# Filler matmuls on the TensorEngine through the first four steps of the mixer pipeline, with the constants wait moved ahead of them

A Trainium2 kernel in raw Bass, reviewed for correctness before it was run.

## The reference

~~~python
import numpy as np
import jax
import jax.numpy as jnp
def _softmax(x, axis=-1):
    return jax.nn.softmax(x, axis=axis)
def _gelu(x):
    return jax.nn.gelu(x, approximate=True)
def _silu(x):
    return jax.nn.silu(x)
def _sigmoid(x):
    return jax.nn.sigmoid(x)
def _layernorm(x, axis=-1, eps=1e-05):
    m = jnp.mean(x, axis=axis, keepdims=True)
    v = jnp.var(x, axis=axis, keepdims=True)
    return (x - m) / jnp.sqrt(v + eps)
def _scatter_add(tgt, idx, src, axis=0):
    return tgt.at[idx].add(src)
def _segment_sum(src, seg, n):
    return jax.ops.segment_sum(src, seg, n)
kernel_name = 'mk_vit_tower_cls_d1_tok_img1024_r4_9b51c9'
def setup_inputs(seed: int=0):
    np.random.seed(seed)
    _w = jnp.asarray
    def _rec_inputs():
        import jax
        import jax.numpy as jnp
        _rk = jax.random.key(seed)
        x = 7.22013e-05 + 1.00017 * jax.random.normal(jax.random.fold_in(_rk, 1), (16, 64, 256, 4), jnp.float32)
        cls_tok = 0.02 * jax.random.normal(jax.random.fold_in(_rk, 5), (1, 1, 256), jnp.float32)
        return (x, cls_tok)
    x, cls_tok = _rec_inputs()
    def _L0_tok_setup():
        import jax, jax.numpy as jnp
        import numpy as np
        B, F, L, H, D = (8, 64, 256, 4, 64)
        MODEL = H * F
        WIN = 128
        def _local_mask():
            m = np.ones((L, L), dtype=bool)
            m = np.tril(m, WIN - 1)
            m = np.triu(m, -(WIN - 1))
            return jnp.asarray(m)
        def _flatten(y):
            n = y.shape[0]
            return y.transpose(0, 2, 3, 1).reshape(n, L, -1)
        key = jax.random.key(seed)
        ks = jax.random.split(key, 12)
        s = lambda n: 1.0 / np.sqrt(n)
        xav = np.sqrt(6.0 / (L + L))
        return {'x': jax.random.normal(ks[0], (B, F, L, H), jnp.float32), 'Wq_w': jax.random.normal(ks[1], (D, F), jnp.float32) * s(F), 'Wq_b': jnp.zeros((D,), jnp.float32), 'Wk_w': jax.random.normal(ks[2], (D, F), jnp.float32) * s(F), 'Wk_b': jnp.zeros((D,), jnp.float32), 'Wv_w': jax.random.normal(ks[3], (D, F), jnp.float32) * s(F), 'Wv_b': jnp.zeros((D,), jnp.float32), 'w_bias': jax.random.uniform(ks[4], (L, L), jnp.float32, -xav, xav), 'out_w': jax.random.normal(ks[5], (H * D, MODEL), jnp.float32) * s(H * D), 'out_b': jnp.zeros((MODEL,), jnp.float32), 'ln_g': jnp.ones((MODEL,), jnp.float32), 'ln_b': jnp.zeros((MODEL,), jnp.float32), 'local_mask': _local_mask()}
    _L0_tok_all = _L0_tok_setup()
    _L0_tok_in = {k: v for k, v in _L0_tok_all.items() if k in ('Wq_w', 'Wq_b', 'Wk_w', 'Wk_b', 'Wv_w', 'Wv_b', 'w_bias', 'out_w', 'out_b', 'ln_g', 'ln_b', 'local_mask')}
    del _L0_tok_all
    def _L0_attn_setup():
        import jax, jax.numpy as jnp
        import numpy as np
        D_MODEL = 256
        D_STATE = 256
        BATCH = 4
        SEQ = 1024
        def _linear_init(key, fan_in, fan_out):
            k1, k2 = jax.random.split(key)
            bound = 1.0 / np.sqrt(fan_in)
            W = jax.random.uniform(k1, (fan_in, fan_out), minval=-bound, maxval=bound, dtype=jnp.float32)
            b = jax.random.uniform(k2, (fan_out,), minval=-bound, maxval=bound, dtype=jnp.float32)
            return (W, b)
        key = jax.random.key(seed)
        ks = jax.random.split(key, 6)
        x = jax.random.normal(ks[0], (BATCH, SEQ, D_MODEL), dtype=jnp.float32)
        W_in, b_in = _linear_init(ks[1], D_MODEL, D_STATE)
        W_r, b_r = _linear_init(ks[2], D_MODEL, D_STATE)
        W_i, b_i = _linear_init(ks[3], D_MODEL, D_STATE)
        W_out, b_out = _linear_init(ks[4], D_STATE, D_MODEL)
        log_a = jax.random.uniform(ks[5], (D_STATE,), minval=-4.0, maxval=-1.0, dtype=jnp.float32)
        return {'x': x, 'W_in': W_in, 'b_in': b_in, 'W_r': W_r, 'b_r': b_r, 'W_i': W_i, 'b_i': b_i, 'W_out': W_out, 'b_out': b_out, 'log_a': log_a}
    _L0_attn_all = _L0_attn_setup()
    _L0_attn_in = {k: v for k, v in _L0_attn_all.items() if k in ('W_in', 'b_in', 'W_r', 'b_r', 'W_i', 'b_i', 'W_out', 'b_out', 'log_a')}
    del _L0_attn_all
    def _L0_ffn_setup():
        import jax, jax.numpy as jnp
        import numpy as np
        import math
        N_EMBD = 256
        HIDDEN = 4 * N_EMBD
        N_EXPERTS = 8
        TOP_K = 2
        B, T = (4, 512)
        def new_gelu(x):
            c = math.sqrt(2.0 / math.pi)
            return 0.5 * x * (1.0 + jnp.tanh(c * (x + 0.044715 * x * x * x)))
        def _moe_forward(x, Wfc_s, bfc_s, Wproj_s, bproj_s, Wr, Wfc, bfc, Wproj, bproj):
            Bb, Tt, C = x.shape
            xf = x.reshape(Bb * Tt, C)
            N = Bb * Tt
            shared = new_gelu(xf @ Wfc_s + bfc_s) @ Wproj_s + bproj_s
            logits = xf @ Wr
            probs = jax.nn.softmax(logits, axis=-1)
            topk_p, topk_i = jax.lax.top_k(probs, TOP_K)
            topk_p = topk_p / jnp.sum(topk_p, axis=-1, keepdims=True)
            gate = jnp.zeros((N, N_EXPERTS), dtype=xf.dtype)
            gate = gate.at[jnp.arange(N)[:, None], topk_i].add(topk_p)
            routed = jnp.zeros_like(xf)
            for e in range(N_EXPERTS):
                h = new_gelu(xf @ Wfc[e] + bfc[e]) @ Wproj[e] + bproj[e]
                routed = routed + h * gate[:, e:e + 1]
            return (shared + routed).reshape(Bb, Tt, C)
        key = jax.random.key(seed)
        ks = jax.random.split(key, 10)
        s = 0.02
        return {'x': jax.random.normal(ks[0], (B, T, N_EMBD), dtype=jnp.float32), 'Wfc_s': jax.random.normal(ks[1], (N_EMBD, HIDDEN), dtype=jnp.float32) * s, 'bfc_s': jnp.zeros((HIDDEN,), dtype=jnp.float32), 'Wproj_s': jax.random.normal(ks[2], (HIDDEN, N_EMBD), dtype=jnp.float32) * s, 'bproj_s': jnp.zeros((N_EMBD,), dtype=jnp.float32), 'Wr': jax.random.normal(ks[3], (N_EMBD, N_EXPERTS), dtype=jnp.float32) * s, 'Wfc': jax.random.normal(ks[4], (N_EXPERTS, N_EMBD, HIDDEN), dtype=jnp.float32) * s, 'bfc': jnp.zeros((N_EXPERTS, HIDDEN), dtype=jnp.float32), 'Wproj': jax.random.normal(ks[5], (N_EXPERTS, HIDDEN, N_EMBD), dtype=jnp.float32) * s, 'bproj': jnp.zeros((N_EXPERTS, N_EMBD), dtype=jnp.float32)}
    _L0_ffn_all = _L0_ffn_setup()
    _L0_ffn_in = {k: v for k, v in _L0_ffn_all.items() if k in ('Wfc_s', 'bfc_s', 'Wproj_s', 'bproj_s', 'Wr', 'Wfc', 'bfc', 'Wproj', 'bproj')}
    del _L0_ffn_all
    return {'x': x, 'cls_tok': cls_tok, 'L0_tok_Wq_w': _L0_tok_in['Wq_w'], 'L0_tok_Wq_b': _L0_tok_in['Wq_b'], 'L0_tok_Wk_w': _L0_tok_in['Wk_w'], 'L0_tok_Wk_b': _L0_tok_in['Wk_b'], 'L0_tok_Wv_w': _L0_tok_in['Wv_w'], 'L0_tok_Wv_b': _L0_tok_in['Wv_b'], 'L0_tok_w_bias': _L0_tok_in['w_bias'], 'L0_tok_out_w': _L0_tok_in['out_w'], 'L0_tok_out_b': _L0_tok_in['out_b'], 'L0_tok_ln_g': _L0_tok_in['ln_g'], 'L0_tok_ln_b': _L0_tok_in['ln_b'], 'L0_tok_local_mask': _L0_tok_in['local_mask'], 'L0_attn_W_in': _L0_attn_in['W_in'], 'L0_attn_b_in': _L0_attn_in['b_in'], 'L0_attn_W_r': _L0_attn_in['W_r'], 'L0_attn_b_r': _L0_attn_in['b_r'], 'L0_attn_W_i': _L0_attn_in['W_i'], 'L0_attn_b_i': _L0_attn_in['b_i'], 'L0_attn_W_out': _L0_attn_in['W_out'], 'L0_attn_b_out': _L0_attn_in['b_out'], 'L0_attn_log_a': _L0_attn_in['log_a'], 'L0_ffn_Wfc_s': _L0_ffn_in['Wfc_s'], 'L0_ffn_bfc_s': _L0_ffn_in['bfc_s'], 'L0_ffn_Wproj_s': _L0_ffn_in['Wproj_s'], 'L0_ffn_bproj_s': _L0_ffn_in['bproj_s'], 'L0_ffn_Wr': _L0_ffn_in['Wr'], 'L0_ffn_Wfc': _L0_ffn_in['Wfc'], 'L0_ffn_bfc': _L0_ffn_in['bfc'], 'L0_ffn_Wproj': _L0_ffn_in['Wproj'], 'L0_ffn_bproj': _L0_ffn_in['bproj']}
def reference(x, cls_tok, L0_tok_Wq_w, L0_tok_Wq_b, L0_tok_Wk_w, L0_tok_Wk_b, L0_tok_Wv_w, L0_tok_Wv_b, L0_tok_w_bias, L0_tok_out_w, L0_tok_out_b, L0_tok_ln_g, L0_tok_ln_b, L0_tok_local_mask, L0_attn_W_in, L0_attn_b_in, L0_attn_W_r, L0_attn_b_r, L0_attn_W_i, L0_attn_b_i, L0_attn_W_out, L0_attn_b_out, L0_attn_log_a, L0_ffn_Wfc_s, L0_ffn_bfc_s, L0_ffn_Wproj_s, L0_ffn_bproj_s, L0_ffn_Wr, L0_ffn_Wfc, L0_ffn_bfc, L0_ffn_Wproj, L0_ffn_bproj):
    import jax
    import jax.numpy as jnp
    def _L0_tok_ref(x, Wq_w, Wq_b, Wk_w, Wk_b, Wv_w, Wv_b, w_bias, out_w, out_b, ln_g, ln_b, local_mask):
        import jax, jax.numpy as jnp
        import numpy as np
        B, F, L, H, D = (8, 64, 256, 4, 64)
        MODEL = H * F
        WIN = 128
        def _local_mask():
            m = np.ones((L, L), dtype=bool)
            m = np.tril(m, WIN - 1)
            m = np.triu(m, -(WIN - 1))
            return jnp.asarray(m)
        def _flatten(y):
            n = y.shape[0]
            return y.transpose(0, 2, 3, 1).reshape(n, L, -1)
        def proj(w, b):
            y = jnp.einsum('nclh,dc->ndlh', x, w) + b[None, :, None, None]
            return _flatten(y)
        q = proj(Wq_w, Wq_b)
        k = proj(Wk_w, Wk_b)
        v = proj(Wv_w, Wv_b)
        wb = w_bias * local_mask.astype(w_bias.dtype)
        ew = jnp.exp(wb)
        ek = jnp.exp(k)
        num = jnp.einsum('ts,nsd->ntd', ew, ek * v)
        den = jnp.einsum('ts,nsd->ntd', ew, ek)
        y = jax.nn.sigmoid(q) * num / den
        h = y @ out_w + out_b + _flatten(x)
        mu = jnp.mean(h, axis=-1, keepdims=True)
        var = jnp.mean(jnp.square(h - mu), axis=-1, keepdims=True)
        return (h - mu) * jax.lax.rsqrt(var + 1e-05) * ln_g + ln_b
    def _L0_attn_ref(x, W_in, b_in, W_r, b_r, W_i, b_i, W_out, b_out, log_a):
        import jax, jax.numpy as jnp
        import numpy as np
        D_MODEL = 256
        D_STATE = 256
        BATCH = 4
        SEQ = 1024
        def _linear_init(key, fan_in, fan_out):
            k1, k2 = jax.random.split(key)
            bound = 1.0 / np.sqrt(fan_in)
            W = jax.random.uniform(k1, (fan_in, fan_out), minval=-bound, maxval=bound, dtype=jnp.float32)
            b = jax.random.uniform(k2, (fan_out,), minval=-bound, maxval=bound, dtype=jnp.float32)
            return (W, b)
        input_projected = jnp.einsum('bsd,de->bse', x, W_in) + b_in
        r_gate = jax.nn.sigmoid(jnp.einsum('bsd,de->bse', x, W_r) + b_r)
        i_gate = jax.nn.sigmoid(jnp.einsum('bsd,de->bse', x, W_i) + b_i)
        a = jax.nn.sigmoid(log_a)
        a_t = a * r_gate
        gated_input = i_gate * input_projected
        b_t = (1.0 - a_t) * gated_input
        def step(h, ab):
            a_s, b_s = ab
            h = a_s * h + b_s
            return (h, h)
        h0 = jnp.zeros((x.shape[0], a_t.shape[-1]), dtype=x.dtype)
        _, hs = jax.lax.scan(step, h0, (jnp.swapaxes(a_t, 0, 1), jnp.swapaxes(b_t, 0, 1)))
        output = jnp.swapaxes(hs, 0, 1)
        return jnp.einsum('bsn,nd->bsd', output, W_out) + b_out
    def _L0_ffn_ref(x, Wfc_s, bfc_s, Wproj_s, bproj_s, Wr, Wfc, bfc, Wproj, bproj):
        import jax, jax.numpy as jnp
        import numpy as np
        import math
        N_EMBD = 256
        HIDDEN = 4 * N_EMBD
        N_EXPERTS = 8
        TOP_K = 2
        B, T = (4, 512)
        def new_gelu(x):
            c = math.sqrt(2.0 / math.pi)
            return 0.5 * x * (1.0 + jnp.tanh(c * (x + 0.044715 * x * x * x)))
        def _moe_forward(x, Wfc_s, bfc_s, Wproj_s, bproj_s, Wr, Wfc, bfc, Wproj, bproj):
            Bb, Tt, C = x.shape
            xf = x.reshape(Bb * Tt, C)
            N = Bb * Tt
            shared = new_gelu(xf @ Wfc_s + bfc_s) @ Wproj_s + bproj_s
            logits = xf @ Wr
            probs = jax.nn.softmax(logits, axis=-1)
            topk_p, topk_i = jax.lax.top_k(probs, TOP_K)
            topk_p = topk_p / jnp.sum(topk_p, axis=-1, keepdims=True)
            gate = jnp.zeros((N, N_EXPERTS), dtype=xf.dtype)
            gate = gate.at[jnp.arange(N)[:, None], topk_i].add(topk_p)
            routed = jnp.zeros_like(xf)
            for e in range(N_EXPERTS):
                h = new_gelu(xf @ Wfc[e] + bfc[e]) @ Wproj[e] + bproj[e]
                routed = routed + h * gate[:, e:e + 1]
            return (shared + routed).reshape(Bb, Tt, C)
        return _moe_forward(x, Wfc_s, bfc_s, Wproj_s, bproj_s, Wr, Wfc, bfc, Wproj, bproj)
    h = _L0_tok_ref(x, L0_tok_Wq_w, L0_tok_Wq_b, L0_tok_Wk_w, L0_tok_Wk_b, L0_tok_Wv_w, L0_tok_Wv_b, L0_tok_w_bias, L0_tok_out_w, L0_tok_out_b, L0_tok_ln_g, L0_tok_ln_b, L0_tok_local_mask)
    h = jnp.concatenate([jnp.broadcast_to(cls_tok, (h.shape[0], 1, h.shape[2])), h], axis=1)
    h = h + _L0_attn_ref(_layernorm(h, axis=-1), L0_attn_W_in, L0_attn_b_in, L0_attn_W_r, L0_attn_b_r, L0_attn_W_i, L0_attn_b_i, L0_attn_W_out, L0_attn_b_out, L0_attn_log_a)
    h = h + _L0_ffn_ref(_layernorm(h, axis=-1), L0_ffn_Wfc_s, L0_ffn_bfc_s, L0_ffn_Wproj_s, L0_ffn_bproj_s, L0_ffn_Wr, L0_ffn_Wfc, L0_ffn_bfc, L0_ffn_Wproj, L0_ffn_bproj)
    return h
_drawn_inputs = setup_inputs
def setup_inputs(seed=0):
    import zlib
    import numpy as np
    out = dict(_drawn_inputs(seed))
    spreads = {'L0_tok_Wq_b': (0.0, 0.8),
     'L0_tok_Wk_b': (0.0, 2.0),
     'L0_tok_Wv_b': (0.0, 0.1),
     'L0_tok_out_b': (0.0, 0.1),
     'L0_tok_ln_g': (1.0, 0.2),
     'L0_tok_ln_b': (0.0, 0.1),
     'L0_ffn_bfc_s': (0.0, 0.1),
     'L0_ffn_bproj_s': (0.0, 0.1),
     'L0_ffn_bfc': (0.0, 0.338),
     'L0_ffn_bproj': (0.0, 0.1)}
    factors = {'cls_tok': 17.888,
     'L0_tok_w_bias': 8.0,
     'L0_attn_b_in': 4.507,
     'L0_attn_W_r': 64.0,
     'L0_attn_b_r': 64.0,
     'L0_attn_b_i': 8.0,
     'L0_attn_log_a': 39.216}
    for name, (base, spread) in spreads.items():
        noise = np.random.default_rng([zlib.crc32(name.encode()), seed]).standard_normal(out[name].shape)
        drawn = base * np.exp(spread * noise) if base else spread * noise
        out[name] = jnp.asarray(drawn.astype(out[name].dtype))
    for name, factor in factors.items():
        out[name] = (out[name] * factor).astype(out[name].dtype)
    return out
~~~

## The kernel before

This version passed the check below.

Parts that the change does not touch are left out, as marked.

~~~python
import concourse.bass as bass
from concourse import mybir
from contextlib import ExitStack
def vit_tower(nc, x, cls_tok, w_proj, bias_t, mask_t, out_w, ln_g, ln_b, w_in, w_r, w_i,
              w_out, b_in, b_r, b_i, b_out, log_a, w_route, fc_w, fc_b, pj_w, pj_b, out):
    F32, F32R, I32, U32, U8 = (mybir.dt.float32, mybir.dt.float32r, mybir.dt.int32,
                               mybir.dt.uint32, mybir.dt.uint8)
    ALU, ACT, AX = mybir.AluOpType, mybir.ActivationFunctionType, mybir.AxisListType
    P = 128
    NIMG, C, LH = x.shape
    H = w_proj.shape[1]
    L = LH // H
    D = C
    M = H * D
    LT, FT = L // P, M // P
    KA = C + 1
    NE = w_route.shape[1]
    HID = fc_w.shape[2]
    HT = HID // P
    BLK = L
    TOK = NIMG * L + 1
    SEQ = L + 1
    CLS_ROW = NIMG * SEQ
    TAIL_ROW = CLS_ROW + 1
    LIST_BLKS = (TOK + BLK - 1) // BLK + 1
    LIST = LIST_BLKS * BLK
    DUMP = NE * LIST
    SBLK = NIMG + 1
    MIN_BLKS = 2
    MAX_BLK = 2 * TOK // BLK + MIN_BLKS * NE
    FIRST_E, GATE_DIFF, GATE2, OUT_ROW = M, M + 1, M + 2, M + 3
    W = M + 4
    EPS = 1e-5
    BIG = 3e38
    v_rows = nc.dram_tensor("v_rows", (DUMP + 2 * P, W), F32, kind="Internal").ap()
    ctx = ExitStack()
    with ctx:
        memory = ctx
        def sb(name, shape, dt=F32):
            return memory.enter_context(nc.sbuf_tensor(name, shape, dt))
        def sem(name):
            return ctx.enter_context(nc.semaphore(name))
        def ps(name, shape):
            return ctx.enter_context(nc.psum_tensor(name, shape, F32))
        ident = sb("ident", [P, P])
        ones_pp = sb("ones_pp", [P, P])
        before = sb("before", [P, P])
        minus_half = sb("minus_half", [P, 2])
        eps = sb("eps", [P, 2])
        carrier = {k: sb(f"carrier_{k}", [1, 1]) for k in
                   ("dve", "end", "count", "pool", "start", "y", "set", "stage", "w", "wh")}
        iota_i = sb("iota_i", [P, NE], I32)
        iota_m = sb("iota_m", [P, NE])
# ... lines 54 to 70 left out
        G_SLOTS = 4
        g_act = sb("g_act", [P, G_SLOTS, BLK])
        GH = sb("GH", [P, HT, BLK], F32R)
        GL = sb("GL", [P, HT, BLK], F32R)
        XH = [sb(f"xh{i}", [P, FT, BLK], F32R) for i in range(2)]
        XL = [sb(f"xl{i}", [P, FT, BLK], F32R) for i in range(2)]
# ... lines 77 to 103 left out
        CXH = sb("CXH", [P, FT, 2], F32R)
        CXL = sb("CXL", [P, FT, 2], F32R)
# ... lines 106 to 128 left out
        X = [sb(f"x{i}", [KA, LH]) for i in range(2)]
        E = sb("E", [P, LT, 2 * M])
        tanh_q = sb("tanh_q", [P, LT, M])
        XR = [sb(f"xr{i}", [P, LT, M]) for i in range(2)]
        rden = sb("rden", [P, LT, M])
        Y = sb("Y", [P, LT, M])
        YT = sb("YT", [P, FT, L])
        H0 = [sb(f"h0_{i}", [P, LT, M]) for i in range(2)]
        H1 = [sb(f"h1_{i}", [P, LT, M]) for i in range(2)]
        U = sb("U", [P, LT, M])
        V = [sb(f"v{i}", [P, LT, W]) for i in range(2)]
        UTH = sb("UTH", [P, FT, L], F32R)
        UTL = sb("UTL", [P, FT, L], F32R)
        TR = sb("TR", [P, FT, L])
        TI = sb("TI", [P, FT, L])
        A = sb("A", [P, FT, L])
        S = sb("S", [P, FT, L])
        HS = sb("HS", [P, FT, L])
# ... lines 147 to 166 left out
        CV = sb("CV", [P, W])
# ... lines 168 to 170 left out
        R = sb("R", [P, 2, W])
# ... lines 172 to 177 left out
        memory = ctx
        ps_proj = ps("ps_proj", [P, H, 256])
        ps_nd = ps("ps_nd", [P, 2, 2 * M])
        ps_t = ps("ps_t", [P, FT, L])
        ps_h = ps("ps_h", [P, LT, M])
        ps_ri = ps("ps_ri", [P, 2, L])
        ps_ip = ps("ps_ip", [P, FT, L])
        ps_lg = ps_ri[:, 0, 0:2 * LT * NE].rearrange("p (t e) -> p t e", e=2 * NE)
        ps_rank = ps_ri[:, 0, 64:64 + LT * NE].rearrange("p (t e) -> p t e", e=NE)
        ps_tot = ps_ri[:, 0, 128:128 + NE]
        fc_loop = [ps_proj[:, 0, :], ps_proj[:, 2, :]]
        y_loop = [ps_nd[:, 0, 0:M], ps_nd[:, 1, 0:M]]
        fc_after = fc_loop + [ps_ri[:, 0, :], ps_ip[:, 0, :]]
        w_loaded, cls_loaded = sem("w_loaded"), sem("cls_loaded")
        proj_loaded, prep_loaded = sem("proj_loaded"), sem("prep_loaded")
        x_loaded = [sem(f"x_loaded{i}") for i in range(2)]
        gate_w_loaded, gate_w_split = sem("gate_w_loaded"), sem("gate_w_split")
        consts, prep, prep_act = sem("consts"), sem("prep"), sem("prep_act")
        ones_in_x, base_stored = sem("ones_in_x"), sem("base_stored")
        proj_ready, exp_done, tq_done = sem("proj_ready"), sem("exp_done"), sem("tq_done")
# ... lines 198 to 238 left out
        DEPTH = 5
        PEEL = DEPTH + DEPTH % 2
# ... lines 241 to 257 left out
        CONSTS = 14
        CLS_MASK, CLS_ROUTE, ROUTE = 16, 28, 16
# ... lines 260 to 274 left out
        W_LOADS = 5
        GATE_W = (w_r, w_i, w_in)
# ... lines 277 to 377 left out
        PARTS = 4
# ... lines 379 to 400 left out
        def mixer_pool(pool):
            pool.memset(minus_half[:], -0.5).then_inc(consts, 1)
            pool.memset(eps[:], EPS).then_inc(consts, 1)
            pool.memset(ones_pp[:], 1.0).then_inc(consts, 1)
            pool.memset(ident[:], 0.0).then_inc(consts, 1)
            pool.memset(zeros[:], 0.0).then_inc(consts, 1)
            pool.memset(tail_rows[:], 0.0).then_inc(consts, 1)
            pool.memset(CV[:], 0.0).then_inc(consts, 1)
            pool.wait_ge(consts, 7)
            pool.affine_select(out=ident[:], in_=ident[:], compare_op=ALU.not_equal, fill=1.0,
                               base=0, pattern=[[-1, P]], channel_multiplier=1).then_inc(consts, 1)
            pool.affine_select(out=before[:], in_=ones_pp[:], compare_op=ALU.is_gt, fill=0.0,
                               base=0, pattern=[[1, P]], channel_multiplier=-1).then_inc(consts, 1)
            pool.iota(iota_i[:], [[1, NE]], base=-NE, channel_multiplier=0).then_inc(consts, 1)
            pool.iota(list_i[:], [[LIST, NE]], base=0, channel_multiplier=0).then_inc(consts, 1)
            pool.iota(block_i[:], [[1, MAX_BLK + 1]], base=0, channel_multiplier=0
                      ).then_inc(consts, 1)
            pool.iota(lines_i[:, 0], [[P, 2]], base=DUMP, channel_multiplier=1)
            pool.iota(lines_i[:, 1], [[P, 2]], base=TAIL_ROW, channel_multiplier=1
                      ).then_inc(consts, 1)
            pool.iota(lines_i[:, 2], [[P, 2]], base=1, channel_multiplier=1).then_inc(consts, 1)
            pool.wait_ge(consts, CONSTS)
            for a in range(2):
                pool.dma_start(out[TAIL_ROW + a * P:TAIL_ROW + (a + 1) * P, :], zeros[:, a, :]
                               ).then_inc(added, 16)
            def cls_inv_std(i, count):
                pool.wait_ge(cls_dve, count)
                pool.tensor_tensor(c_ve[i][:, 0:1], c_mv[i][:, 1:2], eps[0:1, 0:1], ALU.add
                                   ).then_inc(cls_pool, 1)
# ... lines 430 to 515 left out
            expert(NE, 0, *limits(NE), 0)
        def split_product(pe, dst, w, cols, x, width=None):
            parts = [(a, b, k) for a, b in halves for k in range(FT)]
            for q, (a, b, k) in enumerate(parts):
                rhs = x[b][:, k, :] if width is None else x[b][:, k, 0:width]
                last = pe.matmul(dst, w[a][:, k, cols], rhs, start=(q == 0),
                                 stop=(q == len(parts) - 1))
            return last
        def fc(pe, b, i, j, xs, banks):
            if j >= len(banks):
                pe.wait_ge(gelu_done, b * HT + (j - len(banks) + 1))
            split_product(pe, banks[j % len(banks)], (W1H[i], W1L[i]), slice(j * P, (j + 1) * P), xs
                          ).then_inc(fc_ready, 1)
        def project_hidden(pe, b, i, j, banks):
            pe.wait_ge(gl_done, b * HT + (j + 1))
            for a in range(2):
                for q, (g, w) in enumerate(((GH, W2H), (GH, W2L), (GL, W2H))):
                    last = pe.matmul(banks[a], g[:, j, a * P:(a + 1) * P], w[i][:, j, :],
                                     start=(j == 0 and q == 0), stop=(j == HT - 1 and q == 2))
                if j == HT - 1:
                    last.then_inc(y_ps, 1)
        LAG = 3
        def mixer_tensor(pe):
            def columns(row, dst):
                for k in range(FT):
                    for c in range(2):
                        last = pe.matmul(dst[:, 2 * k + c:2 * k + c + 1],
                                         row[0:1, k * P:(k + 1) * P], ones_pp[0:1, 0:1],
                                         start=True, stop=True)
                return last
            def cls_a():
                pe.wait_ge(consts, CONSTS)
                pe.wait_ge(cls_dve, 3)
                columns(c_u, ps_ip[:, 0, :]).then_inc(cls_pe, 1)
                pe.wait_ge(gate_w_split, 6)
                pe.wait_ge(cls_dve, 4)
                for i in range(3):
                    for e in range(FT):
                        dst = ps_ri[:, i // 2, ((i % 2) * FT + e) * 2:((i % 2) * FT + e) * 2 + 2]
                        last = split_product(pe, dst, (gates_h[i], gates_l[i]),
                                             slice(e * P, (e + 1) * P), (c_uh, c_ul))
                last.then_inc(cls_pe, 1)
            def cls_b():
                pe.wait_ge(cls_dve, 7)
                pe.wait_ge(hx_done, 1)
                for k in range(FT):
                    last = pe.matmul(ps_h[0:1, 0, :], c_h[:, k:k + 1], wout_sb[:, k, :],
                                     start=(k == 0), stop=(k == FT - 1))
                last.then_inc(cls_pe, 1)
            def cls_c():
                pe.wait_ge(cls_dve, 10)
                pe.wait_ge(b_done, FT)
                columns(CV, ps_ip[:, 0, :]).then_inc(cls_pe, 1)
                pe.wait_ge(cls_dve, 11)
                pe.wait_ge(prep, 8)
                pe.wait_ge(tanh_done, FT)
                for q, (b, k) in enumerate([(b, k) for b in range(2) for k in range(FT)]):
                    last = pe.matmul(ps_lg[0:2, 0, :], (CXH, CXL)[b][:, k, :], route_hl[:, k, :],
                                     start=(q == 0), stop=(q == 2 * FT - 1))
                last.then_inc(cls_pe, 1)
            def cls_d():
                pe.wait_ge(route_dve, CLS_MASK)
                pe.wait_ge(tanh_done, 2 * FT)
                pe.matmul(ps_tot, ones_r[:], rmask[:, 0, :], start=True, stop=True
                          ).then_inc(cls_pe, 1)
            def head_view(par, lt, h):
                return X[par].rearrange("c (l h) -> c l h", h=H)[:, lt * P:(lt + 1) * P, h]
            def project(n, par, lt):
                pe.wait_ge(x_loaded[par], 8 * (n - par) + 16)
                after(pe, ekv_done, LT * n + lt)
                if lt == 0 and live(n - 5):
                    pe.wait_ge(gelu_done, HT * (n - 4))
                for h in range(H):
                    last = pe.matmul(ps_proj[:, h, :], head_view(par, lt, h), wproj[:, h, :],
                                     start=True, stop=True)
                last.then_inc(proj_ready, 1)
            def transposes(src):
                for lt in range(LT):
                    for f in range(FT):
                        last = pe.transpose(ps_t[:, f, lt * P:(lt + 1) * P],
                                            src[:, lt, f * P:(f + 1) * P], ident[:])
                return last
            def gate_pair(n, e):
                if e == 0:
                    pe.wait_ge(ul_done, n + 1)
                    if live(n - 2):
                        pe.wait_ge(run_ready, n)
                    elif n == 0:
                        pe.wait_ge(cls_dve, 7)
                        pe.wait_ge(cls_act, 2)
                    else:
                        pe.wait_ge(route_dve, 3)
                after(pe, tanh_done, FT * n + e)
                for i in range(2):
                    last = split_product(pe, ps_ri[:, i, :], (gates_h[i], gates_l[i]),
                                         slice(e * P, (e + 1) * P), (UTH, UTL))
                last.then_inc(ri_ready, 1)
            def input_gate(n, e):
                if e == 0:
                    after(pe, b_done, FT * n)
                    if isinstance(n, int) and n == 1:
                        pe.wait_ge(cls_dve, 11)
                split_product(pe, ps_ip[:, e, :], (gates_h[2], gates_l[2]),
                              slice(e * P, (e + 1) * P), (UTH, UTL)).then_inc(ip_ready, 1)
            def transpose_v(n, t, par):
                pe.wait_ge(v_ready, LT * (n + 1))
                pe.wait_ge(yT_sb, at_most(n + 3, NIMG))
                if isinstance(t, int) and t > NIMG:
                    pe.wait_ge(ul_done, NIMG)
                    pe.wait_ge(vl_done, n)
                transposes(V[1 - par]).then_inc(vT_ps, 1)
            def transpose_u(n):
                pe.wait_ge(u_ready, LT * (n + 1))
                after(pe, vl_done, n - 1)
                transposes(U).then_inc(uT_ps, 1)
            def ranks(n):
                pe.wait_ge(mask_done, n + 1)
                for lt in range(LT):
                    for k in range(lt + 1):
                        pe.matmul(ps_rank[:, lt, :], (before_r if k == lt else ones_r)[:],
                                  rmask[:, k, :], start=(k == 0), stop=(k == lt))
                for k in range(LT):
                    last = pe.matmul(ps_tot, ones_r[:], rmask[:, k, :], start=(k == 0),
                                     stop=(k == LT - 1))
                last.then_inc(rank_ready, 1)
            pe.wait_ge(proj_loaded, 16)
            pe.wait_ge(ones_in_x, 2)
            def step(t, par):
                if live(t):
                    project(t, par, 0)
                if live(t - 1):
                    n = t - 1
                    if isinstance(n, int) and n == 0:
                        pe.wait_ge(consts, CONSTS)
                    pe.wait_ge(y_ready, n + 1)
                    after(pe, ul_done, n)
                    transposes(Y).then_inc(yT_ps, 1)
                if live(t - 4):
                    n = t - 4
                    pe.wait_ge(vl_done, n + 1)
                    pe.wait_ge(run_ready, n + 1)
                    pe.wait_ge(tanh_done, at_most(FT * (n + 2), FT * NIMG))
                    for lt in range(LT):
                        for q, (b, k) in enumerate([(b, k) for b in range(2) for k in range(FT)]):
                            last = pe.matmul(ps_lg[:, lt, :],
                                             (XH, XL)[b][par][:, k, lt * P:(lt + 1) * P],
                                             route_hl[:, k, :], start=(q == 0),
                                             stop=(q == 2 * FT - 1))
                    last.then_inc(lg_ready, 1)
                if live(t - 3):
                    n = t - 3
                    pe.wait_ge(scan_done, FT * (n + 1))
                    pe.wait_ge(hx_done, at_most(n + 2, NIMG))
                    for lt in range(LT):
                        for k in range(FT):
                            last = pe.matmul(ps_h[:, lt, :], HS[:, k, lt * P:(lt + 1) * P],
                                             wout_sb[:, k, :], start=(k == 0), stop=(k == FT - 1))
                    last.then_inc(attn_ready, 1)
                if live(t):
                    project(t, par, 1)
                if live(t - 1):
                    n = t - 1
                    if isinstance(n, int) and n == 0:
                        pe.wait_ge(w_loaded, 16 * W_LOADS)
                    pe.wait_ge(yT_sb, n + 1)
                    after(pe, h1_done, n - 1)
                    if isinstance(n, int) and n == 1:
                        pe.wait_ge(cls_row1, 1)
                    for lt in range(LT):
                        for f in range(FT):
                            last = pe.matmul(ps_h[:, lt, :], YT[:, f, lt * P:(lt + 1) * P],
                                             outw_sb[:, f, :], start=(f == 0),
                                             stop=(f == FT - 1))
                        last.then_inc(h_ready, 1)
                if live(t):
                    n = t
                    if isinstance(n, int) and n == 0:
                        pe.wait_ge(prep_act, 1)
                    pe.wait_ge(ekv_done, LT * (n + 1))
                    after(pe, t1_done, LT * n)
                    after(pe, y_done, 2 * (n - 4))
                    for tt in range(LT):
                        for s in range(LT):
                            last = pe.matmul(ps_nd[:, tt, :], ewT[:, s, tt * P:(tt + 1) * P],
                                             E[:, s, :], start=(s == 0), stop=(s == LT - 1))
                        last.then_inc(nd_ready, 1)
                n = t - 4
                for j in range(HT + LAG):
                    if j < HT and live(n):
                        if j == 0 and isinstance(n, int) and n == 0:
                            pe.wait_ge(w_split, 1)
                        if j == 0 and not live(t):
                            pe.wait_ge(gelu_done, HT * n)
                        fc(pe, n, 0, j, (XH[par], XL[par]), fc_loop)
                    if j == 1 and live(n):
                        ranks(n)
                    if j == 3 and live(t - 2):
                        gate_pair(t - 2, 0)
                        input_gate(t - 2, 0)
                    if j == 5 and live(t - 3):
                        transpose_v(t - 3, t, par)
                    if j == 6 and live(t - 2):
                        input_gate(t - 2, 1)
                    if j >= LAG and live(n):
                        if j == LAG and live(t):
                            pe.wait_ge(t1_done, LT * (t + 1))
                        elif j == LAG:
                            after(pe, y_done, 2 * n)
                        project_hidden(pe, n, 0, j - LAG, y_loop)
                    if j == 5 and live(t - 2):
                        gate_pair(t - 2, 1)
                    if j == 6 and isinstance(t, int) and t == 1:
                        cls_a()
                    if j == 7 and live(t - 1):
                        transpose_u(t - 1)
                if isinstance(t, int) and t == 1:
                    cls_b()
                if isinstance(t, int) and t == 2:
                    cls_c()
                if isinstance(t, int) and t == 3:
                    cls_d()
            return step
        def experts_tensor(pe):
            def transpose_rows(b):
                pe.wait_ge(rows_loaded, b * 16 + 16)
                after(pe, xl_ready, b)
                for a in range(2):
                    for f in range(FT):
                        last = pe.transpose(ps_t[:, f, a * P:(a + 1) * P],
                                            R[:, a, f * P:(f + 1) * P], ident[:])
                last.then_inc(pt_ready, 1)
            def block(b, i, g):
                pe.wait_ge(w_split, g + 1)
                pe.wait_ge(xl_ready, b + 1)
                for j in range(HT):
                    fc(pe, b + SBLK, i, j, (XH[0], XL[0]), fc_after)
                    if j >= LAG:
                        if j == LAG:
                            pe.wait_ge(y_done, b * 2 + 2 * SBLK)
                        project_hidden(pe, b + SBLK, i, j - LAG, y_loop)
                transpose_rows(b + 1)
                for j in range(HT - LAG, HT):
                    project_hidden(pe, b + SBLK, i, j, y_loop)
            b = NIMG
            for j in range(HT):
                if j >= len(fc_loop):
                    pe.wait_ge(gelu_done, b * HT + (j - len(fc_loop) + 1))
                split_product(pe, fc_loop[j % 2][:, 0:2], (W1H[0], W1L[0]),
                              slice(j * P, (j + 1) * P), (CXH, CXL)).then_inc(fc_ready, 1)
            pe.wait_ge(vl_done, NIMG)
            transpose_rows(0)
            pe.wait_ge(gl_done, b * HT + HT)
            pe.wait_ge(y_done, 2 * b)
            for j in range(HT):
                for q, (g, w) in enumerate(((GH, W2H), (GH, W2L), (GL, W2H))):
                    last = pe.matmul(y_loop[0][0:2, :], g[:, j, 0:2], w[0][:, j, :],
                                     start=(j == 0 and q == 0), stop=(j == HT - 1 and q == 2))
            last.then_inc(y_ps, 2)
            pe.wait_ge(b_done, FT * NIMG)
            experts(pe, block)
        def experts(eng, block, start=None, finish=None):
            eng.wait_ge(bounds_ready, 1)
            with eng.Fori(0, NE // 2) as pair:
                for i in (1, 0):
                    g = pair * 2 + (2 - i)
                    first = eng.value_load(bounds[0:1, bass.ds(g - 1, 1)], min_val=0,
                                           max_val=MAX_BLK - MIN_BLKS)
                    end = eng.value_load(bounds[0:1, bass.ds(g, 1)], min_val=MIN_BLKS,
                                         max_val=MAX_BLK)
                    if start:
                        start(g, i, pair + (1 - i))
                    with eng.Fori(first, end) as b:
                        block(b, i, g)
                    if finish:
                        finish(g, i)
        def gelu(act, b, i, j, banks, width=BLK):
            act.wait_ge(fc_ready, b * HT + (j + 1))
            if j >= G_SLOTS:
                act.wait_ge(gl_done, b * HT + (j - G_SLOTS + 1))
            act.activation(g_act[:, j % G_SLOTS, 0:width], banks[j % len(banks)][:, 0:width],
                           ACT.Gelu_apprx_tanh, bias=fcb[i][:, j:j + 1]).then_inc(gelu_done, 1)
        def high_g(act, n, j):
            act.wait_ge(gelu_done, n * HT + (j + 1))
            act.copy(GH[:, j, :], g_act[:, j % G_SLOTS, :]).then_inc(gh_done, 1)
        def mixer_scalar(act):
            def exp_and_tanh(n, par, lt):
                act.wait_ge(proj_ready, LT * n + lt + 1)
                after(act, nd_ready, LT * n)
                act.activation(E[:, lt, M:2 * M].rearrange("p (h d) -> p h d", h=H),
                               ps_proj[:, :, D:2 * D], ACT.Exp).then_inc(exp_done, 1)
                after(act, t1_done, LT * n)
                act.activation(tanh_q[:, lt, :].rearrange("p (h d) -> p h d", h=H),
                               ps_proj[:, :, 0:D], ACT.Tanh, scale=0.5)
                after(act, hx_done, n - 1)
                act.copy(XR[par][:, lt, :].rearrange("p (h d) -> p h d", h=H),
                         ps_proj[:, :, 3 * D:4 * D]).then_inc(tq_done, 1)
            def cls_a():
                act.wait_ge(cls_pe, 1)
                act.copy(c_uh[:].rearrange("p k c -> p (k c)"), ps_ip[:, 0, 0:2 * FT]
                         ).then_inc(cls_act, 1)
                act.wait_ge(cls_pe, 2)
                act.wait_ge(prep, 3)
                for i in range(2):
                    for e in range(FT):
                        c = (i * FT + e) * 2
                        last = act.activation(c_g[:, i, e:e + 1], ps_ri[:, 0, c:c + 1],
                                              ACT.Tanh, bias=bhalf[:, i, e:e + 1], scale=0.5)
                last.then_inc(cls_act, 1)
            def tanh_route(n):
                act.wait_ge(dif_done, n + 2)
                act.activation(rtanh[:], rdif[:], ACT.Tanh, scale=0.5).then_inc(route_act, 1)
            def tanh_gates(n, e):
                act.wait_ge(ri_ready, FT * n + e + 1)
                after(act, s_done, n)
                if isinstance(n, int) and n == 0:
                    act.wait_ge(gate_w_split, 6)
                act.activation(TR[:, e, :], ps_ri[:, 0, :], ACT.Tanh, bias=bhalf[:, 0, e:e + 1],
                               scale=0.5)
                act.activation(TI[:, e, :], ps_ri[:, 1, :], ACT.Tanh, bias=bhalf[:, 1, e:e + 1],
                               scale=0.5).then_inc(tanh_done, 1)
            def step(t, par):
                if live(t):
                    exp_and_tanh(t, par, 0)
                if live(t - 1):
                    act.wait_ge(yT_ps, t)
                    act.copy(YT[:], ps_t[:]).then_inc(yT_sb, 1)
                if isinstance(t, int) and t == 0:
                    act.wait_ge(prep, 2)
                    act.activation(ewT[:], ewT[:], ACT.Exp).then_inc(prep_act, 1)
                    act.wait_ge(prep, 4)
                    act.activation(a_exp[:, 0], a_clip[:, 0], ACT.Exp)
                    act.activation(a_exp[:, 1], a_clip[:, 1], ACT.Exp, scale=-1.0
                                   ).then_inc(prep_act, 1)
                if live(t):
                    exp_and_tanh(t, par, 1)
                if isinstance(t, int) and t == 0:
                    act.wait_ge(gate_w_loaded, 48)
                    for i in range(3):
                        act.copy(gates_h[i][:], gates_raw[i]).then_inc(gate_w_split, 1)
                if live(t - 4) and live(t):
                    tanh_route(t - 4)
                n = t - 4
                for j in range(HT + 1):
                    if live(n):
# ... lines 860 to 879 left out
                if isinstance(t, int) and t == 2:
                    act.wait_ge(cls_pe, 4)
                    act.copy(CXH[:].rearrange("p k c -> p (k c)"), ps_ip[:, 0, 0:2 * FT]
                             ).then_inc(cls_act, 1)
                    tanh_route(-1)
# ... lines 885 to 906 left out
        def mixer_vector(dve):
# ... lines 908 to 946 left out
            def constants():
# ... lines 948 to 961 left out
                dve.tensor_tensor(route_hl[:, :, NE:2 * NE], route_sb[:], route_h.bitcast(F32),
                                  ALU.subtract
                                  ).then_inc(prep, 1)
                dve.wait_ge(consts, CONSTS)
                dve.tensor_copy(iota_m[:], iota_i[:])
                dve.tensor_copy(ones_r[:], ones_pp[:])
                dve.tensor_copy(before_r[:], before[:])
                dve.tensor_copy(list_f[:], list_i[:])
# ... lines 970 to 978 left out
            def cls_low():
                dve.wait_ge(cls_act, 1)
                dve.tensor_tensor(c_ul[:].rearrange("p k c -> p (k c)"), ps_ip[:, 0, 0:2 * FT],
                                  c_uh[:].rearrange("p k c -> p (k c)").bitcast(F32), ALU.subtract
                                  ).then_inc(cls_dve, 1)
            def cls_a():
# ... lines 985 to 994 left out
                for e in range(FT):
                    last = dve.scalar_tensor_tensor(c_h[:, e:e + 1], ps_ri[:, 1, 2 * e:2 * e + 1],
                                                    col_raw[:, 3, e:e + 1], c_s[:, e:e + 1],
                                                    ALU.add, ALU.mult)
                last.then_inc(cls_dve, 1)
            def cls_b():
                dve.wait_ge(cls_pe, 3)
                dve.tensor_tensor(c_h1[:], c_row[:], ps_h[0:1, 0, :], ALU.add).then_inc(cls_row1, 1)
                dve.wait_ge(cls_row1, 1)
                dve.tensor_tensor(c_h1[:], c_h1[:], bout_bc[0:1, :], ALU.add).then_inc(cls_row1, 1)
# ... lines 1005 to 1011 left out
            def cls_c():
                count = [0]
                def chain(instruction):
                    count[0] += 1
                    instruction.then_inc(route_dve, 1)
                    dve.wait_ge(route_dve, count[0])
                valid = ident[:, 0:1]
                dve.wait_ge(cls_act, 3)
                dve.tensor_tensor(CXL[:].rearrange("p k c -> p (k c)"), ps_ip[:, 0, 0:2 * FT],
                                  CXH[:].rearrange("p k c -> p (k c)").bitcast(F32), ALU.subtract
                                  ).then_inc(cls_dve, 1)
# ... lines 1023 to 1029 left out
                chain(dve.tensor_scalar(rmask[:], rhit[:], valid, None, ALU.mult))
                assert count[0] == CLS_MASK, count
                dve.tensor_tensor(rdif[:], rmax[1][:], rmax[0][:], ALU.subtract
                                  ).then_inc(dif_done, 1)
# ... lines 1034 to 1047 left out
                dve.tensor_copy(slots[1][:], rslot[:]).then_inc(cls_slots, 1)
                assert count[0] == CLS_ROUTE, count
            def cls_d():
                dve.wait_ge(cls_pe, 6)
                dve.tensor_tensor(run[:], list_f[:], ps_tot, ALU.add).then_inc(run_ready, 1)
            def ekv(n, lt):
                dve.wait_ge(tq_done, LT * n + lt + 1)
                dve.tensor_tensor(E[:, lt, 0:M].rearrange("p (h d) -> p h d", h=H),
                                  ps_proj[:, :, 2 * D:3 * D],
                                  E[:, lt, M:2 * M].rearrange("p (h d) -> p h d", h=H), ALU.mult
                                  ).then_inc(ekv_done, 1)
# ... lines 1059 to 1069 left out
            def step(t, par):
# ... lines 1071 to 1089 left out
                if live(t - 3):
# ... lines 1091 to 1094 left out
                    after(dve, sum_done, n - 1)
                    dve.tensor_tensor(h1[:], h0[:], ps_h[:], ALU.add).then_inc(h1_done, 1)
                    dve_wait(dve, h1_done, n + 1)
                    stats(2, [h1[:, lt, :] for lt in range(LT)], n)
# ... lines 1099 to 1108 left out
                if live(t - 1):
                    n = t - 1
                    dve.wait_ge(h_ready, LT * (n + 1))
                    h0 = H0[1 - par]
                    dve.tensor_tensor(h0[:], XR[1 - par][:], ps_h[:], ALU.add).then_inc(hx_done, 1)
                    dve_wait(dve, hx_done, n + 1)
                    stats(0, [h0[:, lt, :] for lt in range(LT)], n)
# ... lines 1116 to 1196 left out
                if live(t - 2):
# ... lines 1198 to 1200 left out
                    for e in range(FT):
                        dve.scalar_tensor_tensor(S[:, e, :], ps_ip[:, e, :], col_raw[:, 3, e:e + 1],
                                                 S[:, e, :], ALU.add, ALU.mult
                                                 ).then_inc(b_done, 1)
# ... lines 1205 to 1239 left out
        def experts_vector(dve):
            count = [0]
            def chain(instruction):
                count[0] += 1
                instruction.then_inc(count_dve, 1)
                dve.wait_ge(count_dve, count[0])
            dve.wait_ge(run_ready, NIMG + 1)
            chain(dve.tensor_tensor(cnt["size"][:], run[:], list_f[:], ALU.subtract))
# ... lines 1248 to 1251 left out
            chain(dve.tensor_scalar(cnt["blocks"][:], cnt["n"][:], float(MIN_BLKS), None, ALU.max))
            chain(dve.tensor_tensor_scan(cnt["end"][:], ones_pp[:, 0:NE], cnt["blocks"][:],
                                         0.0, ALU.mult, ALU.add))
            dve.memset(bounds[:, 0:1], 0)
# ... lines 1256 to 1260 left out
            dve.tensor_copy(hop[:, NE - 1, :], block_f[:])
            chain(dve.memset(carrier["count"][:], 0.0))
            for e in range(NE - 1):
                last = dve.tensor_scalar(hop[:, e, :], block_f[:], cnt["end"][:, e:e + 1],
# ... lines 1265 to 1349 left out
            with dve.Fori(0, NE // 2 - 1) as pair:
                for i in (1, 0):
                    expert(pair * 2 + (2 - i), i, pair + (1 - i), True)
            expert(NE - 1, 1, NE // 2 - 1, True)
            expert(NE, 0, NE // 2, False)
        block = ctx.enter_context(nc.Block())
# ... lines 1356 to 1375 left out
def kernel(**inputs):
# ... lines 1377 to 1409 left out
    for name, a in list(arrays.items()):
        arrays[name] = a = np.ascontiguousarray(a)
        args.append(nc.dram_tensor(name, a.shape, my.dt.from_np(a.dtype), kind="ExternalInput").ap())
    rows = nimg * (length + 1)
    out = nc.dram_tensor("out", (rows + 1 + 256, m), my.dt.float32, kind="ExternalOutput").ap()
# ... lines 1415 to 1418 left out
~~~

## The change

The TensorEngine sits idle at several points while the pipeline fills, and its clock drops back to the cold rate. The change adds a helper `spare(count, bank)` that multiplies `ones_pp` by itself into PSUM space whose contents nobody needs, and calls it before the loop and at the known gaps of steps 0 to 3. The wait on `consts` moves to the front so that `ones_pp` is complete before its first use. Results should be unchanged, since every filler output is later overwritten or never read.

~~~diff
--- before.py
+++ after.py
@@ -637,17 +637,24 @@
                 for k in range(LT):
                     last = pe.matmul(ps_tot, ones_r[:], rmask[:, k, :], start=(k == 0),
                                      stop=(k == LT - 1))
                 last.then_inc(rank_ready, 1)
+            def spare(count, bank):
+                for _ in range(count):
+                    pe.matmul(bank, ones_pp[:], ones_pp[:], start=True, stop=True)
+            pe.wait_ge(consts, CONSTS)
+            spare(9, ps_h[:, 0, 0:P])
             pe.wait_ge(proj_loaded, 16)
             pe.wait_ge(ones_in_x, 2)
             def step(t, par):
+                if isinstance(t, int) and t == 2:
+                    spare(7, ps_ip[:, 0, 0:P])
                 if live(t):
                     project(t, par, 0)
+                if isinstance(t, int) and t < 2:
+                    spare(3, ps_h[:, 0, 0:P])
                 if live(t - 1):
                     n = t - 1
-                    if isinstance(n, int) and n == 0:
-                        pe.wait_ge(consts, CONSTS)
                     pe.wait_ge(y_ready, n + 1)
                     after(pe, ul_done, n)
                     transposes(Y).then_inc(yT_ps, 1)
                 if live(t - 4):
@@ -670,10 +677,14 @@
                         for k in range(FT):
                             last = pe.matmul(ps_h[:, lt, :], HS[:, k, lt * P:(lt + 1) * P],
                                              wout_sb[:, k, :], start=(k == 0), stop=(k == FT - 1))
                     last.then_inc(attn_ready, 1)
+                if isinstance(t, int) and t == 1:
+                    spare(3, ps_h[:, 0, 0:P])
                 if live(t):
                     project(t, par, 1)
+                if isinstance(t, int) and t == 0:
+                    spare(3, ps_h[:, 0, 0:P])
                 if live(t - 1):
                     n = t - 1
                     if isinstance(n, int) and n == 0:
                         pe.wait_ge(w_loaded, 16 * W_LOADS)
@@ -724,14 +735,19 @@
                         project_hidden(pe, n, 0, j - LAG, y_loop)
                     if j == 5 and live(t - 2):
                         gate_pair(t - 2, 1)
                     if j == 6 and isinstance(t, int) and t == 1:
+                        spare(7, ps_ri[:, 1, 0:P])
                         cls_a()
+                    if j == 7 and isinstance(t, int) and t in (2, 3):
+                        spare(5, ps_proj[:, 0, 0:P])
                     if j == 7 and live(t - 1):
                         transpose_u(t - 1)
                 if isinstance(t, int) and t == 1:
+                    spare(5, ps_ri[:, 0, P:2 * P])
                     cls_b()
                 if isinstance(t, int) and t == 2:
+                    spare(9, ps_proj[:, 0, 0:P])
                     cls_c()
                 if isinstance(t, int) and t == 3:
                     cls_d()
             return step
~~~

## The check

The check is the build for the chip, then a run in the instruction-level simulator with its race detector on. The run must end, and the outputs must be finite and agree with the reference within bounds. The ways it can end:

A. it passes
B. a data race: two accesses to the same memory (SBUF, PSUM or DRAM) that nothing orders, a PSUM bank conflict among them
C. a semaphore race: a wait that different increments can meet, or an increment or clear that is not ordered with a wait and can change what the wait sees
D. deadlock or hang: instructions wait on each other for ever, whether the build finds the cycle, the simulator stops, or the run times out
E. NaN or inf turns up in an output or on the way
F. wrong values: finite, but they differ from the reference by more than the check allows
G. a read of memory that was never written or still holds another tile's data, or an access out of bounds
H. the build refuses the kernel: no space, an operand or instruction that the hardware rules do not allow, or a check of the builder such as low-precision accumulation
I. the chip stops the program with an error

## The review, before the run

The fillers add no increments, so semaphore totals are unchanged. The new hazards are PSUM writes against other engines' accesses, and clearing of written-bits.

**Bank map.** `ps_proj` and `ps_nd` take two 2 KiB banks each. `ps_t`, `ps_h`, `ps_ri` and `ps_ip` take one each, so both halves of `ps_ri` share a bank. The Trainium skill's PSUM page says a TensorE write and a ScalarE or VectorE read in the same bank and quadrant collide even at disjoint columns. Disjoint columns are therefore not enough.

**Moved wait and `ones_pp`.** Pool makes all 14 `consts` increments, and its only wait before them is on its own first seven. No cycle arises. `ones_pp` is complete when `spare` reads it, and no shown code writes it again.

**`ps_h` fillers (before the loop, t = 0, t = 1).** The first real writer is the `h_ready` group at t = 1, later in PE order. No other engine reads the bank earlier. Safe.

**`spare(7, ps_ri[:, 1, 0:P])`, t = 1, j = 6.** `gate_pair` starts at t = 2, the class token's logits (`cls_c`) come at the end of t = 2 and the images' logits at t = 4, so nothing has used `ps_ri` yet. `cls_a` follows on the same engine with `start=(q == 0)`. Safe.

**`spare(7, ps_ip[:, 0, 0:P])`, start of t = 2.** ACT reads the bank into `c_uh` (`cls_act` 1). DVE's `cls_low` waits for that, reads the bank and raises `cls_dve`. PE has already passed `pe.wait_ge(cls_dve, 4)` in `cls_a` and 7 in `cls_b`. Safe.

**`ps_proj` fillers, t = 2 and 3.** In the same step PE passed `pe.wait_ge(ekv_done, LT * (n + 1))`. `ekv` waits for `tq_done`, which follows ACT's last `ps_proj` read. `fc` uses this bank only from t = 4. Safe.

**`spare(5, ps_ri[:, 0, P:2 * P])`, end of t = 1: the least trusted place.**
- `cls_a` on PE has just written columns 0:8 of `ps_ri[:, 0]` and 0:4 of `ps_ri[:, 1]`, then raised `cls_pe` to 2.
- On that signal ACT reads `ps_ri[:, 0, c:c + 1]` four times and raises `cls_act` to 2.
- DVE then reads `ps_ri[:, 1, 2 * e:2 * e + 1]` for `c_h`, and its last increment is the one `cls_b` awaits as `cls_dve` 7.
- The filler stands before `cls_b()`, hence before `pe.wait_ge(cls_dve, 7)`. No `cls_act` 2 wait precedes it either.
- The last class-token wait PE has passed is `cls_dve` 4, which comes before these matmuls and cannot cover reads of their results.

Between `cls_a` and the filler, PE waits only in `transpose_u(0)`, on `u_ready` ≥ 2. That would help only if DVE placed its `cls_a` before finishing U of image 0. Those call sites are left out. However, a filler in front of `cls_b` makes sense only if PE idles there, which means `cls_dve` 7 is still outstanding.

The choice of columns P:2P also suggests columns 0:8 are still live. That protects the bytes but not the bank. The first real reuse, `gate_pair(0, 0)`, takes both `pe.wait_ge(cls_dve, 7)` and `pe.wait_ge(cls_act, 2)` before touching this bank. The filler takes neither.

The old code keeps bank discipline elsewhere. `ekv` waits for `tq_done`, although its data needs only `exp_done`, and `fc_loop` alternates banks.

**Numerics.** `start=True` clears written-bits over the bank, but no accumulation group is open in a target bank at any call. Filler values are 128.0, finite and overwritten before any shown read. Even at the doubtful place the class-token bytes stay intact, so wrong values are unlikely in the simulator.

**Build rules.** Both operands are [128, 128] fp32 and the output is 128 fp32 columns in one bank. This is legal. `HT + LAG` is 11, so j = 6 and j = 7 are reached.

Chances: A 0.24, B 0.70, C 0.01, D 0.01, E 0.01, F 0.01, G 0.01, H 0.01, I 0.00.

Forecast: B

## The result

The version failed with a data race.

~~~text
PsumBankConflict: PSUM bank conflict (core 0): Activation READ(ps_ri) and the earlier PE WRITE(ps_ri) both use PSUM bank 6, partitions 0-31, and nothing orders them: the earlier instruction is PE instruction #109 and engine Activation is only synchronized with PE instructions through #100. Two engines may not access one 2048-byte PSUM bank within the same 32-partition quadrant at the same time, reads included and whether or not their bytes overlap (here partitions 0-127 on PE and 0-127 on Activation): the bank is one single-ported RAM per partition and the hardware does not arbitrate. On trn2 the NEFF runs to completion and NRT reports TRAINIUM_NC_ERROR_TYPE_PSUM_COLLISION (NRT_EXEC_COMPLETED_WITH_ERR, code 1004), a colliding read can return corrupted data and a colliding Activation or DVE write is mostly dropped; measured for every pairing of a PE write, an Activation read or write and a DVE read or write in one block, clean across quadrants and across banks. Order the two with a semaphore wait, or put them on different banks. (neuron-cc's scheduler fences such pairs, in a pass concourse does not run; Tile serializes the accesses to each PSUM bank.)
Prior Instruction I-4331 :  PE Matmult out=[dt.float32@ps_ri_set+128:[[512, 128], [1, 128]]] in=[dt.float32@ones_pp_set:[[128, 128], [1, 128]], dt.float32@ones_pp_set:[[128, 128], [1, 128]]] start_tensor_calc=True stop_tensor_calc=True tile_size=(128, 128) tile_position=(0, 0) 
Current Instruction I-1017 : ACT Activation wait:S[prep]>=3 out=[dt.float32@c_g_set:[[4, 128], [1, 1]]] in=[dt.float32@ps_ri_set:[[512, 128], [1, 1]], dt.float32@bhalf_set:[[4, 128], [1, 1]], 0.5, 0] func=ActivationFunctionType.Tanh 
~~~

## The repair

A later version passed the same check. Against the failing version:

~~~diff
--- before.py
+++ after.py
@@ -737,19 +737,19 @@
                         gate_pair(t - 2, 1)
                     if j == 6 and isinstance(t, int) and t == 1:
                         spare(7, ps_ri[:, 1, 0:P])
                         cls_a()
                     if j == 7 and isinstance(t, int) and t in (2, 3):
                         spare(5, ps_proj[:, 0, 0:P])
                     if j == 7 and live(t - 1):
                         transpose_u(t - 1)
                 if isinstance(t, int) and t == 1:
-                    spare(5, ps_ri[:, 0, P:2 * P])
+                    spare(5, ps_proj[:, 0, 0:P])
                     cls_b()
                 if isinstance(t, int) and t == 2:
                     spare(9, ps_proj[:, 0, 0:P])
                     cls_c()
                 if isinstance(t, int) and t == 3:
                     cls_d()
             return step
         def experts_tensor(pe):
             def transpose_rows(b):
~~~

## Why

**The lines.** At the end of step t = 1 the failing version has:

`spare(5, ps_ri[:, 0, P:2 * P])`
`cls_b()`

`ps_ri` is `[P, 2, L]` in fp32 with L = 256, which is 2 × 256 × 4 = 2048 bytes per partition. It is therefore exactly one PSUM bank. Counting in allocation order, `ps_proj` takes banks 0 and 1, `ps_nd` banks 2 and 3, `ps_t` bank 4, `ps_h` bank 5 and `ps_ri` bank 6. Bank 6 is the one the message names. Columns P:2P keep the filler off the class-token results but leave it in their bank.

**The order of events.**
- At j = 6 of t = 1, `cls_a` on PE writes the gate columns of `ps_ri`. Its last matmul raises `cls_pe` to 2.
- ACT, in its own `cls_a`, waits on `act.wait_ge(cls_pe, 2)` and `act.wait_ge(prep, 3)`, then runs four Tanh reads of `ps_ri[:, 0, c:c + 1]`.
- Meanwhile PE runs `transpose_u(0)` at j = 7 and then the five fillers. Neither waits for ACT's reads. The signal that they are over is `cls_act` 2, and PE first waits for it in `gate_pair(0, 0)` at t = 2.

The reported ACT instruction carries `S[prep]>=3`. It reads `ps_ri` at offset 0 and writes `c_g` at offset 0, so it is the Tanh with i = 0 and e = 0. The PE instruction writes `ps_ri_set+128` from `ones_pp`, so it is a filler.

The numbers agree with this reading. If #100 is the matmul that raised `cls_pe` to 2, the four transposes of `transpose_u(0)` are #101 to #104 and the five fillers are #105 to #109. The message names #109. ACT has waited only for what came before the fillers, and PE has not waited for ACT, so the pair is unordered in both directions. "Earlier" in the message is only the order in which the simulator reached the two.

**The repair.** One line changes: the filler now writes `ps_proj[:, 0, 0:P]`. In the same step PE has already passed `pe.wait_ge(ekv_done, LT * (n + 1))` with n = 1, that is, `ekv_done` ≥ 4. Each `ekv` waits for `tq_done`, which ACT raises with its last read of `ps_proj` for that half. `ekv` is itself the DVE read, and it raises `ekv_done`. Every shown reader of `ps_proj` for images 0 and 1 has therefore finished.

The next writes to `ps_proj` come from PE itself. First `project(2, ...)` overwrites all 256 columns of every head with `start=True`, and only then does `proj_ready` release the readers. This is a cure: the filler and the class-token reads no longer share a bank, and no check is weakened.

The other fillers and the moved `consts` wait are the same in the passing version, so they do not fail this check by themselves.

**Not settled.** DVE also reads bank 6 in its `cls_a`, for `c_h`. PE's wait for that, `cls_dve` 7, likewise stands after the filler. Whether `u_ready` ordered those DVE reads depends on lines left out, and the run stopped at the ACT pair. Placing the filler after waits on `cls_act` 2 and `cls_dve` 7 should also remove the conflict, at the cost of filling less of the gap (not run).

## On a chip

Yes, if a filler and one of the ACT reads access the bank at the same time: the Trainium skill's PSUM page reports, as measured, that a TensorE write beside a ScalarE read in one bank and quadrant raises `PSUM_COLLISION`, and that disjoint columns do not help. The run ends with status 1004 and the colliding read can return wrong data, which here would go into `c_g`, the class token's gate values. The page reports fewer wrong elements for smaller footprints than a whole bank, and each read here is one column. How often the two overlap on a chip is not shown.

## The review in hindsight

The forecast was right, and the review named the failing place and the engine. Two steps decided it. One was to judge the filler by its bank and not by its columns: "Disjoint columns are therefore not enough." The other was to list the waits PE had passed by then and find "No `cls_act` 2 wait precedes it either." The comparison with `gate_pair(0, 0)`, which takes both waits before touching the same bank, showed that the earlier code kept off that bank until both signals had come.

One argument was weaker than the rest. "which means `cls_dve` 7 is still outstanding" infers an ordering from the filler's purpose, not from a line of code, and it concerns the DVE reads. The ACT reads were enough on their own, unless `u_ready`, the one wait between `cls_a` and the filler that can hold PE, ordered them; the lines that raise it are left out. The review granted that this wait might help. The run shows that it did not order the ACT read.

## What to carry to other kernels

When a change adds writes to PSUM space that looks free, check the whole 2 KiB bank and not only the columns. For every other engine that still reads or writes that bank, find the wait that the writing engine has already passed. Check as well that the bank's next access by another engine waits for the new write. A producer's signal orders the reader after the producer, but it does not order the producer's next write after the read; that needs a signal back. The first existing reuse of the bank can show which signals those are, and a new write placed before those waits is suspect.
